# Gram feature slots regrouped into twelve couples and three loose features, with repeated slots filling the padding and one fewer layer-1 chunk

A Trainium2 kernel in raw Bass, reviewed for correctness before it was run.

## The reference

~~~python
import numpy as np
import jax
import jax.numpy as jnp
def _softmax(x, axis=-1):
    return jax.nn.softmax(x, axis=axis)
def _gelu(x):
    return jax.nn.gelu(x, approximate=True)
def _silu(x):
    return jax.nn.silu(x)
def _sigmoid(x):
    return jax.nn.sigmoid(x)
def _layernorm(x, axis=-1, eps=1e-05):
    m = jnp.mean(x, axis=axis, keepdims=True)
    v = jnp.var(x, axis=axis, keepdims=True)
    return (x - m) / jnp.sqrt(v + eps)
def _scatter_add(tgt, idx, src, axis=0):
    return tgt.at[idx].add(src)
def _segment_sum(src, seg, n):
    return jax.ops.segment_sum(src, seg, n)
kernel_name = 'mk_dlrm_tower_d1_rec_r8_a03df4'
def setup_inputs(seed: int=0):
    np.random.seed(seed)
    _w = jnp.asarray
    def _rec_inputs():
        import jax
        import jax.numpy as jnp
        _tk = jax.random.key(seed)
        ids = jnp.stack([jax.random.randint(jax.random.fold_in(_tk, 200 + f), (512,), 0, v, jnp.int32) for f, v in enumerate([125000, 1000, 12500, 12500, 1250, 12500, 1250, 1000, 1000, 1000, 1000, 1000, 12500, 1000, 1000, 1000, 1250, 12500, 1000, 1250, 1250, 1250, 12500, 12500, 12500, 1000])], axis=1)
        tbl_0 = 0.05 * jax.random.normal(jax.random.fold_in(_tk, 500 + 0), (125000, 128), jnp.float32)
        tbl_1 = 0.05 * jax.random.normal(jax.random.fold_in(_tk, 500 + 1), (1000, 128), jnp.float32)
        tbl_2 = 0.05 * jax.random.normal(jax.random.fold_in(_tk, 500 + 2), (12500, 128), jnp.float32)
        tbl_3 = 0.05 * jax.random.normal(jax.random.fold_in(_tk, 500 + 3), (12500, 128), jnp.float32)
        tbl_4 = 0.05 * jax.random.normal(jax.random.fold_in(_tk, 500 + 4), (1250, 128), jnp.float32)
        tbl_5 = 0.05 * jax.random.normal(jax.random.fold_in(_tk, 500 + 5), (12500, 128), jnp.float32)
        tbl_6 = 0.05 * jax.random.normal(jax.random.fold_in(_tk, 500 + 6), (1250, 128), jnp.float32)
        tbl_7 = 0.05 * jax.random.normal(jax.random.fold_in(_tk, 500 + 7), (1000, 128), jnp.float32)
        tbl_8 = 0.05 * jax.random.normal(jax.random.fold_in(_tk, 500 + 8), (1000, 128), jnp.float32)
        tbl_9 = 0.05 * jax.random.normal(jax.random.fold_in(_tk, 500 + 9), (1000, 128), jnp.float32)
        tbl_10 = 0.05 * jax.random.normal(jax.random.fold_in(_tk, 500 + 10), (1000, 128), jnp.float32)
        tbl_11 = 0.05 * jax.random.normal(jax.random.fold_in(_tk, 500 + 11), (1000, 128), jnp.float32)
        tbl_12 = 0.05 * jax.random.normal(jax.random.fold_in(_tk, 500 + 12), (12500, 128), jnp.float32)
        tbl_13 = 0.05 * jax.random.normal(jax.random.fold_in(_tk, 500 + 13), (1000, 128), jnp.float32)
        tbl_14 = 0.05 * jax.random.normal(jax.random.fold_in(_tk, 500 + 14), (1000, 128), jnp.float32)
        tbl_15 = 0.05 * jax.random.normal(jax.random.fold_in(_tk, 500 + 15), (1000, 128), jnp.float32)
        tbl_16 = 0.05 * jax.random.normal(jax.random.fold_in(_tk, 500 + 16), (1250, 128), jnp.float32)
        tbl_17 = 0.05 * jax.random.normal(jax.random.fold_in(_tk, 500 + 17), (12500, 128), jnp.float32)
        tbl_18 = 0.05 * jax.random.normal(jax.random.fold_in(_tk, 500 + 18), (1000, 128), jnp.float32)
        tbl_19 = 0.05 * jax.random.normal(jax.random.fold_in(_tk, 500 + 19), (1250, 128), jnp.float32)
        tbl_20 = 0.05 * jax.random.normal(jax.random.fold_in(_tk, 500 + 20), (1250, 128), jnp.float32)
        tbl_21 = 0.05 * jax.random.normal(jax.random.fold_in(_tk, 500 + 21), (1250, 128), jnp.float32)
        tbl_22 = 0.05 * jax.random.normal(jax.random.fold_in(_tk, 500 + 22), (12500, 128), jnp.float32)
        tbl_23 = 0.05 * jax.random.normal(jax.random.fold_in(_tk, 500 + 23), (12500, 128), jnp.float32)
        tbl_24 = 0.05 * jax.random.normal(jax.random.fold_in(_tk, 500 + 24), (12500, 128), jnp.float32)
        tbl_25 = 0.05 * jax.random.normal(jax.random.fold_in(_tk, 500 + 25), (1000, 128), jnp.float32)
        _rk = jax.random.fold_in(_tk, 7)
        r_dense_features = -0.000520686 + 1.00062 * jax.random.normal(jax.random.fold_in(_rk, 101), (512, 128), jnp.float32)
        W_top1 = 0.0405887 * jax.random.normal(jax.random.fold_in(_tk, 801), (607, 512), jnp.float32)
        W_top2 = 0.0441942 * jax.random.normal(jax.random.fold_in(_tk, 802), (512, 256), jnp.float32)
        W_top3 = 0.0625 * jax.random.normal(jax.random.fold_in(_tk, 803), (256, 1), jnp.float32)
        b_top1 = jnp.zeros((512,), jnp.float32)
        b_top2 = jnp.zeros((256,), jnp.float32)
        return (r_dense_features, ids, tbl_0, tbl_1, tbl_2, tbl_3, tbl_4, tbl_5, tbl_6, tbl_7, tbl_8, tbl_9, tbl_10, tbl_11, tbl_12, tbl_13, tbl_14, tbl_15, tbl_16, tbl_17, tbl_18, tbl_19, tbl_20, tbl_21, tbl_22, tbl_23, tbl_24, tbl_25, W_top1, b_top1, W_top2, b_top2, W_top3)
    r_dense_features, ids, tbl_0, tbl_1, tbl_2, tbl_3, tbl_4, tbl_5, tbl_6, tbl_7, tbl_8, tbl_9, tbl_10, tbl_11, tbl_12, tbl_13, tbl_14, tbl_15, tbl_16, tbl_17, tbl_18, tbl_19, tbl_20, tbl_21, tbl_22, tbl_23, tbl_24, tbl_25, W_top1, b_top1, W_top2, b_top2, W_top3 = _rec_inputs()
    def _L0_rec_setup():
        import jax, jax.numpy as jnp
        import numpy as np
        F = 26
        N = F + 1
        _TRIU_I, _TRIU_J = np.triu_indices(N, k=1)
        key = jax.random.key(seed)
        k1, k2 = jax.random.split(key)
        B, D = (2048, 128)
        dense_features = jax.random.normal(k1, (B, D), dtype=jnp.float32)
        sparse_features = jax.random.normal(k2, (B, F, D), dtype=jnp.float32)
        return {'dense_features': dense_features, 'sparse_features': sparse_features}
    _L0_rec_all = _L0_rec_setup()
    _L0_rec_in = {k: v for k, v in _L0_rec_all.items() if k in ()}
    del _L0_rec_all
    return {'r_dense_features': r_dense_features, 'ids': ids, 'tbl_0': tbl_0, 'tbl_1': tbl_1, 'tbl_2': tbl_2, 'tbl_3': tbl_3, 'tbl_4': tbl_4, 'tbl_5': tbl_5, 'tbl_6': tbl_6, 'tbl_7': tbl_7, 'tbl_8': tbl_8, 'tbl_9': tbl_9, 'tbl_10': tbl_10, 'tbl_11': tbl_11, 'tbl_12': tbl_12, 'tbl_13': tbl_13, 'tbl_14': tbl_14, 'tbl_15': tbl_15, 'tbl_16': tbl_16, 'tbl_17': tbl_17, 'tbl_18': tbl_18, 'tbl_19': tbl_19, 'tbl_20': tbl_20, 'tbl_21': tbl_21, 'tbl_22': tbl_22, 'tbl_23': tbl_23, 'tbl_24': tbl_24, 'tbl_25': tbl_25, 'W_top1': W_top1, 'b_top1': b_top1, 'W_top2': W_top2, 'b_top2': b_top2, 'W_top3': W_top3}
def reference(r_dense_features, ids, tbl_0, tbl_1, tbl_2, tbl_3, tbl_4, tbl_5, tbl_6, tbl_7, tbl_8, tbl_9, tbl_10, tbl_11, tbl_12, tbl_13, tbl_14, tbl_15, tbl_16, tbl_17, tbl_18, tbl_19, tbl_20, tbl_21, tbl_22, tbl_23, tbl_24, tbl_25, W_top1, b_top1, W_top2, b_top2, W_top3):
    import jax
    import jax.numpy as jnp
    def _L0_rec_ref(dense_features, sparse_features):
        import jax, jax.numpy as jnp
        import numpy as np
        F = 26
        N = F + 1
        _TRIU_I, _TRIU_J = np.triu_indices(N, k=1)
        combined = jnp.concatenate([dense_features[:, None, :], sparse_features], axis=1)
        interactions = jnp.einsum('bnd,bmd->bnm', combined, combined)
        interactions_flat = interactions[:, _TRIU_I, _TRIU_J]
        return jnp.concatenate([dense_features, interactions_flat], axis=1)
    e = jnp.stack([tbl_0[ids[:, 0]], tbl_1[ids[:, 1]], tbl_2[ids[:, 2]], tbl_3[ids[:, 3]], tbl_4[ids[:, 4]], tbl_5[ids[:, 5]], tbl_6[ids[:, 6]], tbl_7[ids[:, 7]], tbl_8[ids[:, 8]], tbl_9[ids[:, 9]], tbl_10[ids[:, 10]], tbl_11[ids[:, 11]], tbl_12[ids[:, 12]], tbl_13[ids[:, 13]], tbl_14[ids[:, 14]], tbl_15[ids[:, 15]], tbl_16[ids[:, 16]], tbl_17[ids[:, 17]], tbl_18[ids[:, 18]], tbl_19[ids[:, 19]], tbl_20[ids[:, 20]], tbl_21[ids[:, 21]], tbl_22[ids[:, 22]], tbl_23[ids[:, 23]], tbl_24[ids[:, 24]], tbl_25[ids[:, 25]]], axis=1)
    z = _L0_rec_ref(r_dense_features, e)
    z = z.reshape(z.shape[0], -1)
    h = jnp.concatenate([z, r_dense_features], axis=1)
    h = jnp.maximum(h @ W_top1 + b_top1, 0.0)
    h = jnp.maximum(h @ W_top2 + b_top2, 0.0)
    y = h @ W_top3
    return y
_drawn_inputs = setup_inputs
def setup_inputs(seed=0):
    import zlib
    import numpy as np
    out = dict(_drawn_inputs(seed))
    spreads = {'b_top1': (0.0, 0.1), 'b_top2': (0.0, 0.1)}
    factors = {}
    for name, (base, spread) in spreads.items():
        noise = np.random.default_rng([zlib.crc32(name.encode()), seed]).standard_normal(out[name].shape)
        drawn = base * np.exp(spread * noise) if base else spread * noise
        out[name] = jnp.asarray(drawn.astype(out[name].dtype))
    for name, factor in factors.items():
        out[name] = (out[name] * factor).astype(out[name].dtype)
    return out
~~~

## The kernel before

This version passed the check below.

~~~python
from contextlib import ExitStack
import concourse.bass as bass
from concourse import mybir
ALU = mybir.AluOpType
ACT = mybir.ActivationFunctionType
F32 = mybir.dt.float32
F32R = mybir.dt.float32r
I32 = mybir.dt.int32
P = 128
QUAD = 32
TABLES = 26
FEATURES = TABLES + 1
H1, H2 = 512, 256
M1, M2 = H1 // P, H2 // P
ONEHOT = [1, 7, 8, 9, 10, 11, 13, 14]
GATHERED = [f for f in range(TABLES) if f not in ONEHOT]
SLOTS = [0] + [f + 1 for f in GATHERED] + [f + 1 for f in ONEHOT] + [0]
DENSE_AGAIN = FEATURES
FIRST_ONEHOT = 1 + len(GATHERED)
PER_GROUP = 4
GROUPS = -(-len(GATHERED) // PER_GROUP)
RING = 8
TBL_P = 125
TBL_RING = 3
VEC_RING = 8
ACT_EVERY = 5
ACT_RING = 4
LENGTH = {"dense": 9, "onehot": 35, "group": 4, "gram": 17, "l1": 11, "l2": 9, "l3": 4}
GATHER, START, LANDING = 10.4, 72, 50
WARM_UP = 14
COUPLES = TABLES // 2
CHUNKS = -(-COUPLES // 4)
BLOCK = 4
GRAM_ROWS = (BLOCK - 1) * QUAD + FEATURES + 1
PART = 8
PARTS = P // (PART * BLOCK)
def pair_row(a, b):
    i, j = min(a, b), max(a, b)
    return P + i * FEATURES - i * (i + 1) // 2 + j - i - 1
def takes_second(slot, u):
    if slot == 0 or slot == DENSE_AGAIN:
        return slot == DENSE_AGAIN
    v, second = divmod(slot - 1, 2)
    return bool(second) if v > u else not second
def pe_order(tiles):
    order, clock = [], START
    groups = [("group", t, g) for t in range(tiles) for g in range(GROUPS)]
    landing = {(t, g): LANDING + GATHER * (t * len(GATHERED) + min((g + 1) * PER_GROUP, len(GATHERED)))
               for _, t, g in groups}
    def run(step):
        nonlocal clock
        order.append(step)
        clock += LENGTH[step[0]]
        while groups and landing[groups[0][1:]] <= clock:
            order.append(groups.pop(0))
            clock += LENGTH["group"]
    for h in range(len(ONEHOT)):
        run(("onehot", h, 0))
        if h == 0:
            run(("dense", 0, 0))
    layers = []
    for t in range(tiles):
        while layers and landing[t, GROUPS - 1] > clock:
            run(layers.pop(0))
        while groups and groups[0][1] <= t:
            clock = max(clock, landing[groups[0][1:]])
            run(groups.pop(0))
        for k in range(PARTS):
            run(("gram", t, k))
            while layers and (k == PARTS - 1 or layers[0][0] == "l3" or
                              layers[0][0] == "l1" and layers[0][2] < (1, 3, 4)[k]):
                run(layers.pop(0))
        last_l3 = [("l3", t - 1, 0)] if t else []
        layers = last_l3 + [("l1", t, m) for m in range(M1)] + [("l2", t, m) for m in range(M2)]
    layers[0:2] = layers[1::-1]
    for step in layers + [("l3", tiles - 1, 0)]:
        run(step)
    return order
def dlrm_tower_kernel(nc, dense, ids, ids_rows, tables, w_pairs, w_dense, w_top2, columns, second, out):
    B = dense.shape[0]
    TILES = B // P
    NH = len(ONEHOT)
    DEPTH = tables[ONEHOT[0]].shape[0] // TBL_P
    order = pe_order(TILES)
    units = [s for s in order if s[0] in ("dense", "group", "l3")]
    unit_of = {s: n for n, s in enumerate(units)}
    act_tiles = [n for n in range(NH * DEPTH) if n % ACT_EVERY == ACT_EVERY - 1]
    vec_tiles = [n for n in range(NH * DEPTH) if n % ACT_EVERY != ACT_EVERY - 1]
    def group_tables(g):
        return range(g * PER_GROUP, min((g + 1) * PER_GROUP, len(GATHERED)))
    ctx = ExitStack()
    with ctx:
        def sb(name, shape, dt=F32):
            return ctx.enter_context(nc.sbuf_tensor(name, shape, dt))
        def pb(name, shape, dt=F32):
            return ctx.enter_context(nc.psum_tensor(name, shape, dt))
        def sem(name):
            return ctx.enter_context(nc.semaphore(name))
        feat = sb("feat", [P, B, QUAD])
        dense_rows = sb("dense_rows", [P, TILES, P])
        dense_t = sb("dense_t", [P, B])
        rows = sb("rows", [P, RING, PER_GROUP, P])
        ids_sb = sb("ids_sb", [P, TILES, TABLES], I32)
        ident = sb("ident", [P, P])
        ids_all = sb("ids_all", [P, NH, B], I32)
        row_no_i = sb("row_no_i", [P, DEPTH], I32)
        row_no = sb("row_no", [P, DEPTH])
        minus_row_no = sb("minus_row_no", [P, DEPTH])
        tbl = sb("tbl", [P, TBL_RING, DEPTH, P])
        tbl_hi = sb("tbl_hi", [P, TBL_RING, DEPTH, P], F32R)
        tbl_lo = sb("tbl_lo", [P, TBL_RING, DEPTH, P], F32R)
        vec_onehot = sb("vec_onehot", [P, VEC_RING, B], F32R)
        act_onehot = sb("act_onehot", [P, ACT_RING, B], F32R)
        distance = sb("distance", [P, 2, B])
        w1 = sb("w1", [P, CHUNKS, H1])
        wd2 = sb("wd2", [P, 2, H1])
        wd = wd2[:, 0, :]
        y = wd2[0:1, 1, :]
        w2 = sb("w2", [P, M1, H2])
        columns_sb = sb("columns_sb", [P, M2 + M1 + M2])
        w3, b1, b2 = columns_sb[:, 0:M2], columns_sb[:, M2:M2 + M1], columns_sb[:, M2 + M1:]
        second_sb = sb("second_sb", [P, CHUNKS, PART], I32)
        pairs = sb("pairs", [P, 2, CHUNKS, P])
        h1 = sb("h1", [P, M1, P])
        h2 = sb("h2", [P, M2, P])
        unit_ps = [pb(f"unit_ps{i}", [P, B]) for i in range(2)]
        gram_ps = [pb(f"gram_ps{i}", [P, PART, P]) for i in range(2)]
        mlp_ps = [pb(f"mlp_ps{i}", [P, 4, P]) for i in range(2)]
        rows_landed = [sem(f"rows_landed{r}") for r in range(RING)]
        ids_landed = sem("ids_landed")
        ids_all_landed = [sem(f"ids_all_landed{h}") for h in range(NH)]
        dense_landed = sem("dense_landed")
        tbl_landed = [sem(f"tbl_landed{r}") for r in range(TBL_RING)]
        w1_landed = sem("w1_landed")
        wd_landed = sem("wd_landed")
        w2_landed = sem("w2_landed")
        columns_landed = sem("columns_landed")
        second_landed = sem("second_landed")
        ident_zeroed = sem("ident_zeroed")
        ident_ready = sem("ident_ready")
        iota_ready = sem("iota_ready")
        row_no_ready = sem("row_no_ready")
        pads_zeroed = sem("pads_zeroed")
        pairs_zeroed = sem("pairs_zeroed")
        wd_ready = sem("wd_ready")
        unit_ready = sem("unit_ready")
        unit_stored = sem("unit_stored")
        product_ready = sem("product_ready")
        product_stored = sem("product_stored")
        tbl_hi_ready = sem("tbl_hi_ready")
        tbl_lo_ready = sem("tbl_lo_ready")
        vec_onehot_ready = sem("vec_onehot_ready")
        vec_onehot_used = sem("vec_onehot_used")
        distance_ready = sem("distance_ready")
        act_onehot_ready = sem("act_onehot_ready")
        act_onehot_used = sem("act_onehot_used")
        gram_ready = sem("gram_ready")
        first_stored = sem("first_stored")
        second_stored = sem("second_stored")
        l1_ready = sem("l1_ready")
        h1_stored = sem("h1_stored")
        l2_ready = sem("l2_ready")
        h2_stored = sem("h2_stored")
        out_written = sem("out_written")
        block = ctx.enter_context(nc.Block())
        def halves(h):
            return [slice(0, DEPTH // 2), slice(DEPTH // 2, DEPTH)] if h == 0 else [slice(0, DEPTH)]
        def released(tiles, i, used):
            if tiles[i] % DEPTH == DEPTH - 1:
                return product_ready, tiles[i] // DEPTH + 1
            return used, sum(n % DEPTH != DEPTH - 1 for n in tiles[:i + 1])
        def product_bank(h):
            return gram_ps[h % 2][:, 0:B // P, :].rearrange("p a x -> p (a x)")
        def couple_parts(s, which, part, t):
            lo = s * QUAD + part * PART
            for q in range(4):
                n = len(range(q, COUPLES, 4))
                c0 = s * TABLES + 2 * q + which
                src = gram_ps[part % 2][QUAD * s:QUAD * s + FEATURES + 1, :, c0:c0 + 8 * (n - 1) + 1:8]
                dst = pairs[QUAD * q:QUAD * q + FEATURES + 1, t % 2, 0:n, lo:lo + PART]
                yield dst, src.rearrange("p x c -> p c x"), second_sb[QUAD * q:QUAD * q + FEATURES + 1, 0:n, :]
        @block.sync
        def _(sp):
            def load_table(h):
                if h >= TBL_RING:
                    sp.wait_ge(tbl_lo_ready, h - TBL_RING + 2)
                src = tables[ONEHOT[h]].rearrange("(p k) d -> p k d", k=DEPTH)
                even = TBL_P // 16 * 16
                sp.dma_start(tbl[0:even, h % TBL_RING, :, :], src[0:even]).then_inc(tbl_landed[h % TBL_RING], 16)
                sp.dma_start(tbl[even:TBL_P, h % TBL_RING, :, :], src[even:TBL_P]).then_inc(tbl_landed[h % TBL_RING], 16)
            def load_ids(h):
                sp.dma_start(ids_all[:, h, :], ids_rows[h:h + 1, :].broadcast_to((P, B)))\
                    .then_inc(ids_all_landed[h], 16)
            sp.dma_start(ids_sb[:, :, :], ids.rearrange("p (t f) -> p t f", t=TILES)).then_inc(ids_landed, 16)
            load_table(0)
            load_ids(0)
            load_table(1)
            load_ids(1)
            sp.dma_start(dense_rows[:, :, :], dense.rearrange("(t p) d -> p t d", p=P)).then_inc(dense_landed, 16)
            for h in range(2, NH):
                load_table(h)
                load_ids(h)
            sp.dma_start(second_sb[:, :, :], second.rearrange("p (c x) -> p c x", c=CHUNKS)).then_inc(second_landed, 16)
            sp.dma_start(wd2[:, :, :], w_dense.rearrange("(a p) n -> p a n", p=P)).then_inc(wd_landed, 16)
            sp.wait_ge(product_ready, NH - 2)
            for c in range(CHUNKS):
                sp.dma_start(w1[:, c, :], w_pairs[:, c * H1:(c + 1) * H1]).then_inc(w1_landed, 16)
            sp.dma_start(w2[:, :, :], w_top2.rearrange("(k p) n -> p k n", p=P)).then_inc(w2_landed, 16)
            sp.dma_start(columns_sb[:, :], columns).then_inc(columns_landed, 16)
            sp.wait_ge(unit_stored, len(units))
            sp.dma_start(out.rearrange("(a b) n -> a (b n)", a=1), y[:, :]).then_inc(out_written, 16)
            sp.wait_ge(out_written, 16)
        @block.gpsimd
        def _(pool):
            nc.gpsimd.memset(ident[:, :], 0.0).then_inc(ident_zeroed, 1)
            nc.gpsimd.iota(row_no_i[:, :], [[1, DEPTH]], base=0, channel_multiplier=DEPTH).then_inc(iota_ready, 1)
            pool.wait_ge(ident_zeroed, 1)
            nc.gpsimd.affine_select(out=ident[:, :], in_=ident[:, :], compare_op=ALU.not_equal, fill=1.0,
                                    base=0, pattern=[[-1, P]], channel_multiplier=1).then_inc(ident_ready, 1)
            pool.wait_ge(ids_landed, 16)
            for n in range(TILES * GROUPS):
                t, g = divmod(n, GROUPS)
                if n >= RING:
                    pool.wait_ge(unit_ready, unit_of[("group",) + divmod(n - RING, GROUPS)] + 1)
                for k, i in enumerate(group_tables(g)):
                    f = GATHERED[i]
                    nc.gpsimd.indirect_dma_start(
                        out=rows[:, n % RING, k, :], out_offset=None, in_=tables[f],
                        in_offset=bass.IndirectOffsetOnAxis(ap=ids_sb[:, t, f:f + 1], axis=0),
                    ).then_inc(rows_landed[n % RING], 16)
        @block.scalar
        def _(act):
            def table_hi(h):
                act.wait_ge(tbl_landed[h % TBL_RING], 32 * (h // TBL_RING + 1))
                if h >= TBL_RING:
                    act.wait_ge(product_ready, h - TBL_RING + 1)
                for ks in halves(h):
                    nc.scalar.activation(tbl_hi[0:TBL_P, h % TBL_RING, ks, :], tbl[0:TBL_P, h % TBL_RING, ks, :],
                                         ACT.Copy).then_inc(tbl_hi_ready, 1)
            def onehot_tiles(h):
                if h == 0:
                    act.wait_ge(row_no_ready, 2)
                act.wait_ge(ids_all_landed[h], 16)
                mine = [(i, n % DEPTH) for i, n in enumerate(act_tiles) if n // DEPTH == h]
                for i, k in mine:
                    if i >= 2:
                        act.wait_ge(act_onehot_ready, i - 1)
                    nc.scalar.activation(distance[0:TBL_P, i % 2, :], ids_all[0:TBL_P, h, :], ACT.Square,
                                         bias=minus_row_no[0:TBL_P, k:k + 1]).then_inc(distance_ready, 1)
                for i, k in mine:
                    if i >= ACT_RING:
                        act.wait_ge(*released(act_tiles, i - ACT_RING, act_onehot_used))
                    act.wait_ge(distance_ready, i + 1)
                    nc.scalar.activation(act_onehot[0:TBL_P, i % ACT_RING, :], distance[0:TBL_P, i % 2, :], ACT.Relu,
                                         bias=1.0, scale=-1.0).then_inc(act_onehot_ready, 1)
            table_hi(0)
            onehot_tiles(0)
            table_hi(1)
            for step in order:
                kind, a, b = step
                if kind == "onehot":
                    if a + 1 < NH:
                        onehot_tiles(a + 1)
                    if a + 2 < NH:
                        table_hi(a + 2)
                    act.wait_ge(product_ready, a + 1)
                    nc.scalar.activation(feat[:, :, FIRST_ONEHOT + a], product_bank(a), ACT.Copy)\
                        .then_inc(product_stored, 1)
                elif kind in ("dense", "group"):
                    ps = unit_ps[unit_of[step] % 2]
                    act.wait_ge(unit_ready, unit_of[step] + 1)
                    if kind == "dense":
                        nc.scalar.activation(dense_t[:, :].rearrange("p (t s x) -> p t s x", t=TILES, s=BLOCK),
                                             ps[:, :].rearrange("p (t x s) -> p t s x", t=TILES, s=BLOCK), ACT.Copy)
                        nc.scalar.activation(feat[:, :, 0], ps[:, :], ACT.Copy)
                        last = nc.scalar.activation(feat[:, :, DENSE_AGAIN], ps[:, :], ACT.Copy)
                    else:
                        n, s = len(group_tables(b)), 1 + group_tables(b)[0]
                        last = nc.scalar.activation(feat[:, a * P:(a + 1) * P, s:s + n],
                                                    ps[:, 0:n * P].rearrange("p (k x) -> p x k", x=P), ACT.Copy)
                    last.then_inc(unit_stored, 1)
                elif kind == "gram":
                    act.wait_ge(gram_ready, PARTS * a + b + 1)
                    if a == 0 and b == 0:
                        act.wait_ge(pairs_zeroed, 1)
                    if a >= 2 and b == 0:
                        act.wait_ge(l1_ready, M1 * (a - 1))
                    for s in range(4):
                        for dst, src, _ in couple_parts(s, 0, b, a):
                            last = nc.scalar.activation(dst, src, ACT.Copy)
                        last.then_inc(first_stored, 1)
                elif kind == "l1":
                    act.wait_ge(l1_ready, M1 * a + b + 1)
                    if a == 0 and b == 0:
                        act.wait_ge(columns_landed, 16)
                    if a and b == 0:
                        act.wait_ge(l2_ready, M2 * a)
                    nc.scalar.activation(h1[:, b, :], mlp_ps[b % 2][:, 0, :], ACT.Relu, bias=b1[:, b:b + 1])\
                        .then_inc(h1_stored, 1)
                elif kind == "l2":
                    act.wait_ge(l2_ready, M2 * a + b + 1)
                    if a and b == 0:
                        act.wait_ge(unit_ready, unit_of["l3", a - 1, 0] + 1)
                    nc.scalar.activation(h2[:, b, :], mlp_ps[b % 2][:, 1, :], ACT.Relu, bias=b2[:, b:b + 1])\
                        .then_inc(h2_stored, 1)
                elif kind == "l3":
                    act.wait_ge(unit_ready, unit_of[step] + 1)
                    if a == 0:
                        act.wait_ge(wd_ready, 1)
                    nc.scalar.activation(y[:, a * P:(a + 1) * P].rearrange("p (x s) -> p s x", s=BLOCK),
                                         unit_ps[unit_of[step] % 2][0:1, 0:P].rearrange("p (s x) -> p s x", s=BLOCK),
                                         ACT.Copy).then_inc(unit_stored, 1)
        @block.vector
        def _(dve):
            dve.wait_ge(iota_ready, 1)
            nc.vector.tensor_copy(row_no[:, :], row_no_i[:, :]).then_inc(row_no_ready, 1)
            nc.vector.tensor_scalar(minus_row_no[:, :], row_no_i[:, :], -1.0, None, ALU.mult).then_inc(row_no_ready, 1)
            nc.vector.memset(pairs[:, :, :, :], 0.0).then_inc(pairs_zeroed, 1)
            nc.vector.memset(feat[:, :, FEATURES + 1:QUAD], 0.0).then_inc(pads_zeroed, 1)
            dve.wait_ge(row_no_ready, 2)
            for h in range(NH):
                if h >= TBL_RING:
                    dve.wait_ge(product_ready, h - TBL_RING + 1)
                for c, ks in enumerate(halves(h)):
                    dve.wait_ge(tbl_hi_ready, h + 1 + min(h, 1) + c)
                    nc.vector.tensor_tensor(tbl_lo[0:TBL_P, h % TBL_RING, ks, :], tbl[0:TBL_P, h % TBL_RING, ks, :],
                                            tbl_hi[0:TBL_P, h % TBL_RING, ks, :].bitcast(F32), ALU.subtract)\
                        .then_inc(tbl_lo_ready, 1)
                    dve.wait_ge(ids_all_landed[h], 16)
                    for i, n in enumerate(vec_tiles):
                        k = n % DEPTH
                        if n // DEPTH != h or not ks.start <= k < ks.stop:
                            continue
                        if i >= VEC_RING:
                            dve.wait_ge(*released(vec_tiles, i - VEC_RING, vec_onehot_used))
                        nc.vector.tensor_scalar(vec_onehot[0:TBL_P, i % VEC_RING, :], ids_all[0:TBL_P, h, :],
                                                row_no[0:TBL_P, k:k + 1], None, ALU.is_equal)\
                            .then_inc(vec_onehot_ready, 1)
            dve.wait_ge(wd_landed, 16)
            nc.vector.tensor_tensor(wd[:, :], wd2[:, 0, :], wd2[:, 1, :], ALU.add).then_inc(wd_ready, 1)
            dve.wait_ge(second_landed, 16)
            for t in range(TILES):
                for part in range(PARTS):
                    for s in range(4):
                        dve.wait_ge(first_stored, 4 * (PARTS * t + part) + s + 1)
                        for dst, src, mask in couple_parts(s, 1, part, t):
                            last = nc.vector.copy_predicated(dst, mask, src)
                    last.then_inc(second_stored, 1)
        @block.tensor
        def _(pe):
            pe.wait_ge(ident_ready, 1)
            for _ in range(WARM_UP):
                nc.tensor.matmul(unit_ps[0][:, 0:P], ident[:, :], ident[:, :], start=True, stop=True)
            def bank(step):
                u = unit_of[step]
                if u >= 2:
                    pe.wait_ge(unit_stored, u - 1)
                return unit_ps[u % 2]
            def dense_unit():
                pe.wait_ge(dense_landed, 16)
                ps = bank(("dense", 0, 0))
                for t in range(TILES):
                    last = nc.tensor.transpose(ps[:, t * P:(t + 1) * P], dense_rows[:, t, :], ident[:, :])
                last.then_inc(unit_ready, 1)
            def group(t, g):
                n = t * GROUPS + g
                ps = bank(("group", t, g))
                pe.wait_ge(rows_landed[n % RING],
                           sum(16 * len(group_tables(m % GROUPS)) for m in range(n % RING, n + 1, RING)))
                for k in range(len(group_tables(g))):
                    last = nc.tensor.transpose(ps[:, k * P:(k + 1) * P], rows[:, n % RING, k, :], ident[:, :])
                last.then_inc(unit_ready, 1)
            def onehot_product(h):
                if h >= 2:
                    pe.wait_ge(product_stored, h - 1)
                for k in range(DEPTH):
                    if k in (ks.start for ks in halves(h)):
                        pe.wait_ge(tbl_lo_ready, h + 1 + min(h, 1) + k // (DEPTH // 2))
                    n = h * DEPTH + k
                    if n in act_tiles:
                        i = act_tiles.index(n)
                        pe.wait_ge(act_onehot_ready, i + 1)
                        tile, used = act_onehot[0:TBL_P, i % ACT_RING, :], act_onehot_used
                    else:
                        i = vec_tiles.index(n)
                        pe.wait_ge(vec_onehot_ready, i + 1)
                        tile, used = vec_onehot[0:TBL_P, i % VEC_RING, :], vec_onehot_used
                    nc.tensor.matmul(product_bank(h), tbl_hi[0:TBL_P, h % TBL_RING, k, :], tile,
                                     start=(k == 0), stop=False)
                    nc.tensor.matmul(product_bank(h), tbl_lo[0:TBL_P, h % TBL_RING, k, :], tile,
                                     start=False, stop=(k == DEPTH - 1))\
                        .then_inc(product_ready if k == DEPTH - 1 else used, 1)
            def gram(t, part):
                n = PARTS * t + part
                if part == 0:
                    if t == 0:
                        pe.wait_ge(pads_zeroed, 1)
                        pe.wait_ge(product_stored, NH)
                    pe.wait_ge(unit_stored, unit_of["group", t, GROUPS - 1] + 1)
                if n >= 2:
                    pe.wait_ge(second_stored, n - 1)
                for x in range(PART):
                    b = t * P + (part * PART + x) * BLOCK
                    last = nc.tensor.matmul(gram_ps[part % 2][0:GRAM_ROWS, x, 0:BLOCK * TABLES],
                                            feat[:, b:b + BLOCK, :].rearrange("p s f -> p (s f)")[:, 0:GRAM_ROWS],
                                            feat[:, b:b + BLOCK, 1:FEATURES], start=True, stop=True)
                last.then_inc(gram_ready, 1)
            def layer1(t, m):
                if t == 0 and m == 0:
                    pe.wait_ge(w1_landed, 16 * CHUNKS)
                    pe.wait_ge(wd_ready, 1)
                if t and m < 2:
                    pe.wait_ge(h2_stored, M2 * (t - 1) + m + 1)
                if m >= 2:
                    pe.wait_ge(h1_stored, M1 * t + m - 1)
                ps = mlp_ps[m % 2][:, 0, :]
                nc.tensor.matmul(ps, wd[:, m * P:(m + 1) * P], dense_t[:, t * P:(t + 1) * P], start=True, stop=False)
                if m == 0:
                    pe.wait_ge(second_stored, PARTS * (t + 1))
                for c in range(CHUNKS):
                    k = QUAD * min(4, COUPLES - 4 * c)
                    last = nc.tensor.matmul(ps, w1[0:k, c, m * P:(m + 1) * P], pairs[0:k, t % 2, c, :],
                                            start=False, stop=(c == CHUNKS - 1))
                last.then_inc(l1_ready, 1)
            def layer2(t, m):
                if t == 0 and m == 0:
                    pe.wait_ge(w2_landed, 16)
                for k in range(M1):
                    if m == 0:
                        pe.wait_ge(h1_stored, M1 * t + max(k + 1, M1 - 1))
                    last = nc.tensor.matmul(mlp_ps[m % 2][:, 1, :], w2[:, k, m * P:(m + 1) * P], h1[:, k, :],
                                            start=(k == 0), stop=(k == M1 - 1))
                last.then_inc(l2_ready, 1)
            def layer3(t):
                ps = bank(("l3", t, 0))
                for k in range(M2):
                    pe.wait_ge(h2_stored, M2 * t + k + 1)
                    last = nc.tensor.matmul(ps[0:1, 0:P], w3[:, k:k + 1], h2[:, k, :],
                                            start=(k == 0), stop=(k == M2 - 1))
                last.then_inc(unit_ready, 1)
            for kind, a, b in order:
                if kind == "dense":
                    dense_unit()
                elif kind == "group":
                    group(a, b)
                elif kind == "onehot":
                    onehot_product(a)
                elif kind == "gram":
                    gram(a, b)
                elif kind == "l1":
                    layer1(a, b)
                elif kind == "l2":
                    layer2(a, b)
                elif kind == "l3":
                    layer3(a)
def kernel(**inputs):
    import numpy as np
    from concourse import bacc
    from concourse.bass_utils import run_bass_kernel_spmd
    nc = bacc.Bacc("TRN2", target_bir_lowering=False, num_devices=1)
    arrays = {}
    def arg(name, a):
        a = np.ascontiguousarray(a)
        arrays[name] = a
        return nc.dram_tensor(name, a.shape, mybir.dt.from_np(a.dtype), kind="ExternalInput").ap()
    given = {k: np.asarray(v) for k, v in inputs.items()}
    B = given["ids"].shape[0]
    w_top1 = given["W_top1"]
    w_pairs = np.zeros((P, CHUNKS, H1), w_top1.dtype)
    second = np.zeros((P, CHUNKS, PART), np.int32)
    for u in range(COUPLES):
        c, q = divmod(u, 4)
        for slot in range(FEATURES + 1):
            other = 1 + 2 * u + int(takes_second(slot, u))
            second[QUAD * q + slot, c] = takes_second(slot, u)
            if slot != 2 + 2 * u:
                w_pairs[QUAD * q + slot, c] = w_top1[pair_row(SLOTS[slot], SLOTS[other])]
    dense = arg("dense", given["r_dense_features"])
    ids = arg("ids", given["ids"].reshape(B // P, P, TABLES).transpose(1, 0, 2).reshape(P, -1))
    ids_rows = arg("ids_rows", given["ids"].T[ONEHOT])
    tables = [arg(f"tbl_{f}_dram", given[f"tbl_{f}"]) for f in range(TABLES)]
    args = [
        arg("w_pairs", w_pairs.reshape(P, -1)),
        arg("w_dense", np.concatenate([w_top1[:P], w_top1[-P:]])),
        arg("w_top2", given["W_top2"]),
        arg("columns", np.concatenate([given[k].reshape(-1, P).T for k in ("W_top3", "b_top1", "b_top2")], axis=1)),
        arg("second", second.reshape(P, -1)),
    ]
    out = nc.dram_tensor("out", (B, 1), F32, kind="ExternalOutput").ap()
    dlrm_tower_kernel(nc, dense, ids, ids_rows, tables, *args, out)
    r = run_bass_kernel_spmd(nc, [arrays], core_ids=[0])
    return r.results[0]["out"]
~~~

## The change

The 27 features are split into twelve couples plus three loose features, instead of thirteen couples plus one. The pair products then fill exactly three 128-row chunks, and layer 1 drops a matmul per output block. The five spare slots of each 32-slot sample hold copies of the loose features, so every gram row carries finite data and the zero fills of `feat` and `pairs` are removed. The three products among the loose features go into two spare rows of quadrant 0 through an extra predicated copy, ordered by a new semaphore.

~~~diff
--- before.py
+++ after.py
@@ -13,11 +13,14 @@
 H1, H2 = 512, 256
 M1, M2 = H1 // P, H2 // P
 ONEHOT = [1, 7, 8, 9, 10, 11, 13, 14]
 GATHERED = [f for f in range(TABLES) if f not in ONEHOT]
-SLOTS = [0] + [f + 1 for f in GATHERED] + [f + 1 for f in ONEHOT] + [0]
-DENSE_AGAIN = FEATURES
-FIRST_ONEHOT = 1 + len(GATHERED)
+SLOTS = [0] + [f + 1 for f in GATHERED] + [f + 1 for f in ONEHOT[2:] + ONEHOT[:2]]
+COUPLES = (FEATURES - 3) // 2
+LOOSE = [0, 2 * COUPLES + 1, 2 * COUPLES + 2]
+SLOTS += [SLOTS[s] for s in LOOSE] + [SLOTS[LOOSE[0]], SLOTS[LOOSE[2]]]
+def onehot_slot(h):
+    return LOOSE[1 + h] if h < 2 else 1 + len(GATHERED) + h - 2
 PER_GROUP = 4
 GROUPS = -(-len(GATHERED) // PER_GROUP)
 RING = 8
 TBL_P = 125
@@ -27,22 +30,27 @@
 ACT_RING = 4
 LENGTH = {"dense": 9, "onehot": 35, "group": 4, "gram": 17, "l1": 11, "l2": 9, "l3": 4}
 GATHER, START, LANDING = 10.4, 72, 50
 WARM_UP = 14
-COUPLES = TABLES // 2
-CHUNKS = -(-COUPLES // 4)
+CHUNKS = COUPLES // 4
 BLOCK = 4
-GRAM_ROWS = (BLOCK - 1) * QUAD + FEATURES + 1
 PART = 8
 PARTS = P // (PART * BLOCK)
 def pair_row(a, b):
     i, j = min(a, b), max(a, b)
     return P + i * FEATURES - i * (i + 1) // 2 + j - i - 1
 def takes_second(slot, u):
-    if slot == 0 or slot == DENSE_AGAIN:
-        return slot == DENSE_AGAIN
+    if slot in LOOSE or slot >= FEATURES:
+        return FEATURES <= slot < FEATURES + len(LOOSE)
     v, second = divmod(slot - 1, 2)
     return bool(second) if v > u else not second
+def pair_of_row(slot, u):
+    if slot >= FEATURES + len(LOOSE):
+        a = LOOSE[0] if slot == QUAD - 2 else LOOSE[2]
+        b = {0: LOOSE[1], 4: LOOSE[2]}.get(u, a)
+    else:
+        a, b = slot, 1 + 2 * u + int(takes_second(slot, u))
+    return None if SLOTS[a] == SLOTS[b] or slot == 2 + 2 * u else (a, b)
 def pe_order(tiles):
     order, clock = [], START
     groups = [("group", t, g) for t in range(tiles) for g in range(GROUPS)]
     landing = {(t, g): LANDING + GATHER * (t * len(GATHERED) + min((g + 1) * PER_GROUP, len(GATHERED)))
@@ -75,9 +83,9 @@
     layers[0:2] = layers[1::-1]
     for step in layers + [("l3", tiles - 1, 0)]:
         run(step)
     return order
-def dlrm_tower_kernel(nc, dense, ids, ids_rows, tables, w_pairs, w_dense, w_top2, columns, second, out):
+def dlrm_tower_kernel(nc, dense, ids, ids_rows, tables, w_pairs, w_dense, w_top2, columns, masks, out):
     B = dense.shape[0]
     TILES = B // P
     NH = len(ONEHOT)
     DEPTH = tables[ONEHOT[0]].shape[0] // TBL_P
@@ -118,9 +126,9 @@
         y = wd2[0:1, 1, :]
         w2 = sb("w2", [P, M1, H2])
         columns_sb = sb("columns_sb", [P, M2 + M1 + M2])
         w3, b1, b2 = columns_sb[:, 0:M2], columns_sb[:, M2:M2 + M1], columns_sb[:, M2 + M1:]
-        second_sb = sb("second_sb", [P, CHUNKS, PART], I32)
+        masks_sb = sb("masks_sb", [P, CHUNKS + 2, PART], I32)
         pairs = sb("pairs", [P, 2, CHUNKS, P])
         h1 = sb("h1", [P, M1, P])
         h2 = sb("h2", [P, M2, P])
         unit_ps = [pb(f"unit_ps{i}", [P, B]) for i in range(2)]
@@ -134,15 +142,14 @@
         w1_landed = sem("w1_landed")
         wd_landed = sem("wd_landed")
         w2_landed = sem("w2_landed")
         columns_landed = sem("columns_landed")
-        second_landed = sem("second_landed")
+        masks_landed = sem("masks_landed")
         ident_zeroed = sem("ident_zeroed")
         ident_ready = sem("ident_ready")
         iota_ready = sem("iota_ready")
         row_no_ready = sem("row_no_ready")
-        pads_zeroed = sem("pads_zeroed")
-        pairs_zeroed = sem("pairs_zeroed")
+        repeats_stored = sem("repeats_stored")
         wd_ready = sem("wd_ready")
         unit_ready = sem("unit_ready")
         unit_stored = sem("unit_stored")
         product_ready = sem("product_ready")
@@ -155,8 +162,9 @@
         act_onehot_ready = sem("act_onehot_ready")
         act_onehot_used = sem("act_onehot_used")
         gram_ready = sem("gram_ready")
         first_stored = sem("first_stored")
+        quadrant_stored = sem("quadrant_stored")
         second_stored = sem("second_stored")
         l1_ready = sem("l1_ready")
         h1_stored = sem("h1_stored")
         l2_ready = sem("l2_ready")
@@ -173,13 +181,18 @@
             return gram_ps[h % 2][:, 0:B // P, :].rearrange("p a x -> p (a x)")
         def couple_parts(s, which, part, t):
             lo = s * QUAD + part * PART
             for q in range(4):
-                n = len(range(q, COUPLES, 4))
                 c0 = s * TABLES + 2 * q + which
-                src = gram_ps[part % 2][QUAD * s:QUAD * s + FEATURES + 1, :, c0:c0 + 8 * (n - 1) + 1:8]
-                dst = pairs[QUAD * q:QUAD * q + FEATURES + 1, t % 2, 0:n, lo:lo + PART]
-                yield dst, src.rearrange("p x c -> p c x"), second_sb[QUAD * q:QUAD * q + FEATURES + 1, 0:n, :]
+                src = gram_ps[part % 2][QUAD * s:QUAD * (s + 1), :, c0:c0 + 8 * (CHUNKS - 1) + 1:8]
+                dst = pairs[QUAD * q:QUAD * (q + 1), t % 2, :, lo:lo + PART]
+                yield dst, src.rearrange("p x c -> p c x"), masks_sb[QUAD * q:QUAD * (q + 1), 0:CHUNKS, :]
+        def loose_part(s, part, t):
+            lo = s * QUAD + part * PART
+            c0 = s * TABLES + LOOSE[1] - 1
+            src = gram_ps[part % 2][QUAD * s:QUAD * (s + 1), :, c0:c0 + 2]
+            return (pairs[0:QUAD, t % 2, 0:2, lo:lo + PART], masks_sb[0:QUAD, CHUNKS:CHUNKS + 2, :],
+                    src.rearrange("p x c -> p c x"))
         @block.sync
         def _(sp):
             def load_table(h):
                 if h >= TBL_RING:
@@ -199,9 +212,9 @@
             sp.dma_start(dense_rows[:, :, :], dense.rearrange("(t p) d -> p t d", p=P)).then_inc(dense_landed, 16)
             for h in range(2, NH):
                 load_table(h)
                 load_ids(h)
-            sp.dma_start(second_sb[:, :, :], second.rearrange("p (c x) -> p c x", c=CHUNKS)).then_inc(second_landed, 16)
+            sp.dma_start(masks_sb[:, :, :], masks.rearrange("p (c x) -> p c x", x=PART)).then_inc(masks_landed, 16)
             sp.dma_start(wd2[:, :, :], w_dense.rearrange("(a p) n -> p a n", p=P)).then_inc(wd_landed, 16)
             sp.wait_ge(product_ready, NH - 2)
             for c in range(CHUNKS):
                 sp.dma_start(w1[:, c, :], w_pairs[:, c * H1:(c + 1) * H1]).then_inc(w1_landed, 16)
@@ -263,27 +276,24 @@
                         onehot_tiles(a + 1)
                     if a + 2 < NH:
                         table_hi(a + 2)
                     act.wait_ge(product_ready, a + 1)
-                    nc.scalar.activation(feat[:, :, FIRST_ONEHOT + a], product_bank(a), ACT.Copy)\
+                    nc.scalar.activation(feat[:, :, onehot_slot(a)], product_bank(a), ACT.Copy)\
                         .then_inc(product_stored, 1)
                 elif kind in ("dense", "group"):
                     ps = unit_ps[unit_of[step] % 2]
                     act.wait_ge(unit_ready, unit_of[step] + 1)
                     if kind == "dense":
                         nc.scalar.activation(dense_t[:, :].rearrange("p (t s x) -> p t s x", t=TILES, s=BLOCK),
                                              ps[:, :].rearrange("p (t x s) -> p t s x", t=TILES, s=BLOCK), ACT.Copy)
-                        nc.scalar.activation(feat[:, :, 0], ps[:, :], ACT.Copy)
-                        last = nc.scalar.activation(feat[:, :, DENSE_AGAIN], ps[:, :], ACT.Copy)
+                        last = nc.scalar.activation(feat[:, :, 0], ps[:, :], ACT.Copy)
                     else:
                         n, s = len(group_tables(b)), 1 + group_tables(b)[0]
                         last = nc.scalar.activation(feat[:, a * P:(a + 1) * P, s:s + n],
                                                     ps[:, 0:n * P].rearrange("p (k x) -> p x k", x=P), ACT.Copy)
                     last.then_inc(unit_stored, 1)
                 elif kind == "gram":
                     act.wait_ge(gram_ready, PARTS * a + b + 1)
-                    if a == 0 and b == 0:
-                        act.wait_ge(pairs_zeroed, 1)
                     if a >= 2 and b == 0:
                         act.wait_ge(l1_ready, M1 * (a - 1))
                     for s in range(4):
                         for dst, src, _ in couple_parts(s, 0, b, a):
@@ -314,10 +324,8 @@
         def _(dve):
             dve.wait_ge(iota_ready, 1)
             nc.vector.tensor_copy(row_no[:, :], row_no_i[:, :]).then_inc(row_no_ready, 1)
             nc.vector.tensor_scalar(minus_row_no[:, :], row_no_i[:, :], -1.0, None, ALU.mult).then_inc(row_no_ready, 1)
-            nc.vector.memset(pairs[:, :, :, :], 0.0).then_inc(pairs_zeroed, 1)
-            nc.vector.memset(feat[:, :, FEATURES + 1:QUAD], 0.0).then_inc(pads_zeroed, 1)
             dve.wait_ge(row_no_ready, 2)
             for h in range(NH):
                 if h >= TBL_RING:
                     dve.wait_ge(product_ready, h - TBL_RING + 1)
@@ -335,17 +343,28 @@
                             dve.wait_ge(*released(vec_tiles, i - VEC_RING, vec_onehot_used))
                         nc.vector.tensor_scalar(vec_onehot[0:TBL_P, i % VEC_RING, :], ids_all[0:TBL_P, h, :],
                                                 row_no[0:TBL_P, k:k + 1], None, ALU.is_equal)\
                             .then_inc(vec_onehot_ready, 1)
+            dve.wait_ge(unit_stored, unit_of["dense", 0, 0] + 1)
+            dve.wait_ge(product_stored, 2)
+            n = FEATURES
+            nc.vector.tensor_copy(feat[:, :, n], feat[:, :, LOOSE[0]]).then_inc(repeats_stored, 1)
+            nc.vector.tensor_copy(feat[:, :, n + 1:n + 3], feat[:, :, LOOSE[1]:LOOSE[2] + 1]).then_inc(repeats_stored, 1)
+            nc.vector.tensor_copy(feat[:, :, n + 3:n + 5], feat[:, :, LOOSE[0]:LOOSE[2] + 1:LOOSE[2]])\
+                .then_inc(repeats_stored, 1)
             dve.wait_ge(wd_landed, 16)
             nc.vector.tensor_tensor(wd[:, :], wd2[:, 0, :], wd2[:, 1, :], ALU.add).then_inc(wd_ready, 1)
-            dve.wait_ge(second_landed, 16)
+            dve.wait_ge(masks_landed, 16)
             for t in range(TILES):
                 for part in range(PARTS):
                     for s in range(4):
                         dve.wait_ge(first_stored, 4 * (PARTS * t + part) + s + 1)
-                        for dst, src, mask in couple_parts(s, 1, part, t):
-                            last = nc.vector.copy_predicated(dst, mask, src)
+                        for q, (dst, src, mask) in enumerate(couple_parts(s, 1, part, t)):
+                            copy = nc.vector.copy_predicated(dst, mask, src)
+                            if q == 0:
+                                copy.then_inc(quadrant_stored, 1)
+                        dve.wait_ge(quadrant_stored, 4 * (PARTS * t + part) + s + 1)
+                        last = nc.vector.copy_predicated(*loose_part(s, part, t))
                     last.then_inc(second_stored, 1)
         @block.tensor
         def _(pe):
             pe.wait_ge(ident_ready, 1)
@@ -393,17 +412,17 @@
             def gram(t, part):
                 n = PARTS * t + part
                 if part == 0:
                     if t == 0:
-                        pe.wait_ge(pads_zeroed, 1)
+                        pe.wait_ge(repeats_stored, 3)
                         pe.wait_ge(product_stored, NH)
                     pe.wait_ge(unit_stored, unit_of["group", t, GROUPS - 1] + 1)
                 if n >= 2:
                     pe.wait_ge(second_stored, n - 1)
                 for x in range(PART):
                     b = t * P + (part * PART + x) * BLOCK
-                    last = nc.tensor.matmul(gram_ps[part % 2][0:GRAM_ROWS, x, 0:BLOCK * TABLES],
-                                            feat[:, b:b + BLOCK, :].rearrange("p s f -> p (s f)")[:, 0:GRAM_ROWS],
+                    last = nc.tensor.matmul(gram_ps[part % 2][:, x, 0:BLOCK * TABLES],
+                                            feat[:, b:b + BLOCK, :].rearrange("p s f -> p (s f)"),
                                             feat[:, b:b + BLOCK, 1:FEATURES], start=True, stop=True)
                 last.then_inc(gram_ready, 1)
             def layer1(t, m):
                 if t == 0 and m == 0:
@@ -417,10 +436,9 @@
                 nc.tensor.matmul(ps, wd[:, m * P:(m + 1) * P], dense_t[:, t * P:(t + 1) * P], start=True, stop=False)
                 if m == 0:
                     pe.wait_ge(second_stored, PARTS * (t + 1))
                 for c in range(CHUNKS):
-                    k = QUAD * min(4, COUPLES - 4 * c)
-                    last = nc.tensor.matmul(ps, w1[0:k, c, m * P:(m + 1) * P], pairs[0:k, t % 2, c, :],
+                    last = nc.tensor.matmul(ps, w1[:, c, m * P:(m + 1) * P], pairs[:, t % 2, c, :],
                                             start=False, stop=(c == CHUNKS - 1))
                 last.then_inc(l1_ready, 1)
             def layer2(t, m):
                 if t == 0 and m == 0:
@@ -466,16 +484,17 @@
     given = {k: np.asarray(v) for k, v in inputs.items()}
     B = given["ids"].shape[0]
     w_top1 = given["W_top1"]
     w_pairs = np.zeros((P, CHUNKS, H1), w_top1.dtype)
-    second = np.zeros((P, CHUNKS, PART), np.int32)
+    masks = np.zeros((P, CHUNKS + 2, PART), np.int32)
+    masks[QUAD - 2:QUAD, CHUNKS:] = 1
     for u in range(COUPLES):
         c, q = divmod(u, 4)
-        for slot in range(FEATURES + 1):
-            other = 1 + 2 * u + int(takes_second(slot, u))
-            second[QUAD * q + slot, c] = takes_second(slot, u)
-            if slot != 2 + 2 * u:
-                w_pairs[QUAD * q + slot, c] = w_top1[pair_row(SLOTS[slot], SLOTS[other])]
+        for slot in range(QUAD):
+            masks[QUAD * q + slot, c] = takes_second(slot, u)
+            pair = pair_of_row(slot, u)
+            if pair:
+                w_pairs[QUAD * q + slot, c] = w_top1[pair_row(SLOTS[pair[0]], SLOTS[pair[1]])]
     dense = arg("dense", given["r_dense_features"])
     ids = arg("ids", given["ids"].reshape(B // P, P, TABLES).transpose(1, 0, 2).reshape(P, -1))
     ids_rows = arg("ids_rows", given["ids"].T[ONEHOT])
     tables = [arg(f"tbl_{f}_dram", given[f"tbl_{f}"]) for f in range(TABLES)]
@@ -483,9 +502,9 @@
         arg("w_pairs", w_pairs.reshape(P, -1)),
         arg("w_dense", np.concatenate([w_top1[:P], w_top1[-P:]])),
         arg("w_top2", given["W_top2"]),
         arg("columns", np.concatenate([given[k].reshape(-1, P).T for k in ("W_top3", "b_top1", "b_top2")], axis=1)),
-        arg("second", second.reshape(P, -1)),
+        arg("masks", masks.reshape(P, -1)),
     ]
     out = nc.dram_tensor("out", (B, 1), F32, kind="ExternalOutput").ap()
     dlrm_tower_kernel(nc, dense, ids, ids_rows, tables, *args, out)
     r = run_bass_kernel_spmd(nc, [arrays], core_ids=[0])
~~~

## The check

The check is the build for the chip, then a run in the instruction-level simulator with its race detector on. The run must end, and the outputs must be finite and agree with the reference within bounds. The ways it can end:

A. it passes
B. a data race: two accesses to the same memory (SBUF, PSUM or DRAM) that nothing orders, a PSUM bank conflict among them
C. a semaphore race: a wait that different increments can meet, or an increment or clear that is not ordered with a wait and can change what the wait sees
D. deadlock or hang: instructions wait on each other for ever, whether the build finds the cycle, the simulator stops, or the run times out
E. NaN or inf turns up in an output or on the way
F. wrong values: finite, but they differ from the reference by more than the check allows
G. a read of memory that was never written or still holds another tile's data, or an access out of bounds
H. the build refuses the kernel: no space, an operand or instruction that the hardware rules do not allow, or a check of the builder such as low-precision accumulation
I. the chip stops the program with an error

## The review, before the run

**Index layout, the riskiest part.** `COUPLES` = 12, `CHUNKS` = 3, `LOOSE` = [0, 25, 26], and `SLOTS` has 27 + 5 = 32 entries.
- `onehot_slot` gives 25, 26, then 19..24. This matches `ONEHOT[2:] + ONEHOT[:2]`.
- The repeats 27..31 stand for slots 0, 25, 26, 0, 26. The three `tensor_copy` calls write exactly these; `LOOSE[0]:LOOSE[2] + 1:LOOSE[2]` is 0:27:26, so slots 0 and 26.

Pair coverage:
- Couple against couple gives C(24,2) = 276 pairs. The second row of a couple against its own column is dropped by `slot == 2 + 2 * u`.
- Loose against couples gives 3·24 = 72: slots 0, 25, 26 take the first member and 27..29 the second.
- Rows 30 and 31 in chunks 0 and 1 (u = 0 and 4, both q = 0) hold (0,25), (0,26) and (26,25). The (26,26) entry keeps zero weight because its `SLOTS` match.
- The total is 351, as the reference needs.

`loose_part` reads columns `s*26+24` and `+25`, slots 25 and 26 of the same sample. The maximum is 103, inside the 104 columns written. The mask covers rows 30..31 of quadrant 0 only. The argument order `(dst, mask, src)` matches the call.

**Uninitialised reads.** Both memsets are gone.
- `feat`: slot 0 comes from the dense copy, 1..18 from groups, 19..26 from one-hots and 27..31 from DVE. Every column of the 128-wide stationary operand is therefore written.
- `gram_ps`: all 128 rows are now written over 104 columns.
- `pairs`: ACT writes 32 rows in each of four quadrants and all three chunks. Columns `s*32 + part*8` cover 0..127. Layer 1 therefore reads no unwritten rows, and zero weights meet finite values.

**Ordering of the repeats.**
- In `pe_order` the first group lands at 91.6, before clock 107. Dense is therefore unit 1 and DVE waits for `unit_stored` ≥ 2. All its increments come from ACT in program order.
- `product_stored` ≥ 2 covers slots 25 and 26.
- PE waits `repeats_stored` ≥ 3, and three increments exist.
- DVE writes slots 27..31 while ACT may still write other slots. The elements are disjoint; `pairs` already had such interleaved access by ACT and DVE.

**Overlap in `pairs`.** The q = 0 predicated copy and the loose copy both write rows 30..31 of chunks 0 and 1. The Trainium skill's Vector engine page says consecutive DVE ops are not a fence for each other's data. Here q = 0 increments `quadrant_stored`, and DVE waits for `4 * (PARTS * t + part) + s + 1`, exactly one per (t, part, s). ACT's earlier write is covered by `first_stored`.

**PSUM reuse.** `second_stored` is now raised by the loose copy of s = 3, the last DVE read of that part. PE's `second_stored` ≥ n − 1 therefore still protects both gram banks. ACT and DVE remain in different quadrants, since DVE starts quadrant s only after `first_stored` for s. The PSUM page's bank-by-quadrant rule is respected.

**`pairs` reuse across tiles.** ACT waits `l1_ready` ≥ 4(a−1) before refilling a half. DVE follows through `first_stored`. Safe.

**Deadlock.** DVE's new waits ahead of the repeats are for the first group, the dense unit and the first two products. All one-hots precede any gram in `order`, and none needs DVE work placed after those waits. No cycle.

**Counts and shapes.** `w1_landed` waits 16·3 for three DMAs. `masks` is [128, 40], viewed as [128, 5, 8]. Layer 1 uses K = 128 on both operands. No removed name is still referenced. SBUF use shrinks and PSUM stays at eight banks.

**Numerics.** The fp32 products and the hi/lo table split are unchanged; only the summation grouping differs.

**Least trust:** the loose copy over rows already written by q = 0, together with the weight placement for rows 30 and 31. Both work out on paper. A smaller doubt is a builder objecting to `tensor_copy` within one tensor, but the source and destination elements are disjoint.

Chances: A 91%, B 3%, C 1%, D 1%, E 0.5%, F 1.5%, G 0.5%, H 1%, I 0.5%.

Forecast: A.

## The result

The version passed the check.

## An earlier try

An earlier version of this change failed with a data race:

~~~text
RaceCondition: Single-core race (core 0)
WRITE(pairs) without proper synchronization with prior op WRITE(pairs) which is DVE instruction #68, but this WRITE is only synchronized with DVE instructions through #66.
Prior Instruction I-958 : DVE CopyPredicated wait:S[first_stored]>=1 out=[dt.float32@pairs_set:[[768, 32], [128, 3], [1, 8]]] in=[dt.int32@masks_sb_set:[[40, 32], [1, 24]], dt.float32@gram_ps0_set+1:[[1024, 32], [8, 3], [128, 8]]] 
Current Instruction I-962 : DVE CopyPredicated out=[dt.float32@pairs_set:[[768, 32], [128, 2], [1, 8]]] in=[dt.int32@masks_sb_set+24:[[40, 32], [1, 16]], dt.float32@gram_ps0_set+24:[[1024, 32], [1, 2], [128, 8]]] 
~~~

From that version to this one:

~~~diff
--- before.py
+++ after.py
@@ -163,6 +163,7 @@
         act_onehot_used = sem("act_onehot_used")
         gram_ready = sem("gram_ready")
         first_stored = sem("first_stored")
+        quadrant_stored = sem("quadrant_stored")
         second_stored = sem("second_stored")
         l1_ready = sem("l1_ready")
         h1_stored = sem("h1_stored")
@@ -357,8 +358,11 @@
                 for part in range(PARTS):
                     for s in range(4):
                         dve.wait_ge(first_stored, 4 * (PARTS * t + part) + s + 1)
-                        for dst, src, mask in couple_parts(s, 1, part, t):
-                            nc.vector.copy_predicated(dst, mask, src)
+                        for q, (dst, src, mask) in enumerate(couple_parts(s, 1, part, t)):
+                            copy = nc.vector.copy_predicated(dst, mask, src)
+                            if q == 0:
+                                copy.then_inc(quadrant_stored, 1)
+                        dve.wait_ge(quadrant_stored, 4 * (PARTS * t + part) + s + 1)
                         last = nc.vector.copy_predicated(*loose_part(s, part, t))
                     last.then_inc(second_stored, 1)
         @block.tensor
~~~

## Why

**Two DVE writes with overlapping footprints.** The earlier try decides this place. It issued the four couple copies and then the loose copy with no wait between them, and the detector reported `WRITE(pairs) without proper synchronization with prior op WRITE(pairs)`. Both outputs start at partition 0 with 32 partitions. One covers three chunks, the other the first two, in the same eight columns.

The DVE counts fit the message. Two row-number ops, nine `tbl_lo` subtractions and 52 one-hot tiles make 63. The three repeat copies are then 64 to 66, the `wd` add 67 and the first predicated copy 68. "Through #66" is thus what `repeats_stored` carried to DVE by way of PE, ACT and `first_stored`. Program order on DVE added nothing.

The fix puts an increment on `q == 0` and the wait `dve.wait_ge(quadrant_stored, 4 * (PARTS * t + part) + s + 1)` before the loose copy. `PARTS` is 4, so there are 16 increments per tile, and each loop body meets exactly its own. The copies for q = 1 to 3 write partitions 32 to 127 and need no such wait. Dropping the `+ 1` would let the preceding trip's increment meet the wait, which would leave the same gap (not run).

**Selected elements against access patterns.** `takes_second` returns false for slots 30 and 31, so the q = 0 mask is zero there. The loose mask is set only on those two rows. The selected elements never coincide, yet the detector judged the access patterns. The runs do not tell whether values would have gone wrong without the wait.

**Repeats in place of zero fills.** PE waits `repeats_stored` ≥ 3 and there are exactly three increments. DVE reads slots 0, 25 and 26 after `unit_stored` ≥ 2 and `product_stored` ≥ 2. The dense unit is number 1 because the first group lands at 91.6, before clock 107. The three copies read slots 0, 25 and 26 and write 27 to 31, so they do not depend on each other. A missing repeat, with PE's wait lowered to match, would leave never-written columns in the stationary operand, which the simulator fills with NaN (not run).

**`pairs` without a memset.** ACT writes 32 rows in all four quadrants for all three chunks. The ranges `s * QUAD + part * PART` cover 128 columns. Layer 1 at full K reads only written bytes, and rows with zero weight meet finite data.

**Weights.** Couples against couples give 276 pairs, loose against couples 72 and loose against loose 3, which is the 351 needed. Rows 30 and 31 hold the loose products in chunks 0 and 1 of quadrant 0, which are u = 0 and u = 4, as `{0: LOOSE[1], 4: LOOSE[2]}` has it. Writing 1 for 4 there would place a weight in quadrant 1 and give wrong sums (not run).

**PSUM reuse.** `second_stored` now sits on the loose copy of s = 3, the last DVE read of a part. PE's wait for n − 1 therefore covers the new read too. Left on the last couple copy, it would have let PE overwrite a bank still being read (not run).

The pass shows that all of this holds together. Only `quadrant_stored` was tested by its absence.

## On a chip

No chip run is shown. ACT and DVE may read one gram bank at the same time in different quadrants, which the Trainium skill's PSUM page reports as clean on trn2. That `copy_predicated` leaves unselected elements untouched on silicon rests on the code's reliance on it and the simulator pass.

## The review in hindsight

The forecast was right. The step that decided it was the paragraph on overlap in `pairs`: it named the q = 0 copy and the loose copy as the pair at risk, and counted one `quadrant_stored` increment per (t, part, s) against the wait. The earlier try failed between exactly those two instructions, so the place of least trust was also well chosen.

One statement there is loose. It says both copies write rows 30 and 31. The q = 0 mask is zero on those rows, as `return FEATURES <= slot < FEATURES + len(LOOSE)` shows for slots 30 and 31. What overlaps is the access patterns, over all 32 partitions of two chunks. The conclusion stands, since the detector judged the patterns.

## What to carry to other kernels

When a change adds a second masked write into a region that the same engine has just written, compare the whole access patterns and not only the elements the masks select: the race detector reported the pair although the masks were disjoint. Program order on VectorE did not count as ordering, so put an increment on the earlier write and a wait before the later one, and count the increments per innermost trip. When a new instruction becomes the last reader of a buffer, check that the release semaphore has moved to it.
